# A change to a kernel

A Trainium2 kernel in raw Bass. Each change is traced through the code before it is run; then its result is given, and at the end why.

## The inputs

The reference program's inputs, by name, type and shape:

~~~text
x: float32 [8, 256, 256]
ctx_1024: float32 [8, 256, 256]
mask_Bx1xSxS2_if1: int32 [8, 1, 256, 256]
mask_BxSxS2_if1: int32 [8, 256, 256]
L0_xattn_wq: float32 [256, 256]
L0_xattn_bq: float32 [256]
L0_xattn_wk: float32 [256, 256]
L0_xattn_bk: float32 [256]
L0_xattn_wv: float32 [256, 256]
L0_xattn_bv: float32 [256]
L0_xattn_wo: float32 [256, 256]
L0_xattn_bo: float32 [256]
L0_ffn_W1: float32 [8, 256, 1024]
L0_ffn_b1: float32 [8, 1024]
L0_ffn_W2: float32 [8, 1024, 256]
L0_ffn_b2: float32 [8, 256]
L0_ffn_Wr: float32 [256, 8]
L0_ffn_br: float32 [8]
L1_ffn_w_gate: int32 [768, 256]
L1_ffn_w_up: int32 [768, 256]
L1_ffn_w_down: int32 [256, 768]
L2_xattn_Wq: float32 [256, 256]
L2_xattn_Wkv: float32 [512, 256]
L2_xattn_Wo: float32 [256, 256]
L2_ffn_Wg: float32 [256, 8]
L2_ffn_bg: float32 [8]
L2_ffn_W1: float32 [8, 256, 1024]
L2_ffn_b1: float32 [8, 1024]
L2_ffn_W2: float32 [8, 1024, 256]
L2_ffn_b2: float32 [8, 256]
L3_xattn_Wq: float32 [256, 256]
L3_xattn_bq: float32 [256]
L3_xattn_Wk: float32 [256, 256]
L3_xattn_bk: float32 [256]
L3_xattn_Wv: float32 [256, 256]
L3_xattn_bv: float32 [256]
L3_xattn_Wo: float32 [256, 256]
L3_xattn_bo: float32 [256]
L3_ffn_g_info: float32 [12, 2, 256]
L3_ffn_W_qkv: float32 [256, 768]
L3_ffn_W_proj: float32 [256, 256]
L3_ffn_b_proj: float32 [256]
~~~

## The kernel

This version passes the check below. Parts that the changes do not touch are left out, as marked.

~~~python
from contextlib import ExitStack
import numpy as np
import concourse.bass as bass
from concourse import mybir
F32 = mybir.dt.float32
BF16 = mybir.dt.bfloat16
I32 = mybir.dt.int32
U32 = mybir.dt.uint32
ALU = mybir.AluOpType
ACT = mybir.ActivationFunctionType
AX = mybir.AxisListType
P = 128
B, S, D = 8, 256, 256
TOK = B * S
NT = TOK // P
# ... lines 16 to 18 left out
EPS = 1e-5
# ... lines 20 to 28 left out
class Scope:
    def __init__(self, nc, name):
        self.nc, self.name, self.ctx, self.sems, self.blocks = nc, name, ExitStack(), [], ExitStack()
# ... lines 32 to 45 left out
    def sb(self, name, shape, dt=F32):
        return self.ctx.enter_context(self.nc.sbuf_tensor(f"{self.name}_{name}", shape, dt))
    def ps(self, name, shape, dt=F32):
        return self.ctx.enter_context(self.nc.psum_tensor(f"{self.name}_{name}", shape, dt))
    def sem(self, name):
        self.sems.append(self.ctx.enter_context(self.nc.semaphore(f"{self.name}_{name}")))
# ... lines 52 to 82 stand in the diff
        W = {n: s.sb(n, [P, DC, D]) for n in names}
        Bc = {n: s.sb(n, [P, DC]) for n in ("bq", "bk") if w.get(n) is not None}
        Br = {n: s.sb(n, [P, D]) for n in ("bv", "bo") if w.get(n) is not None}
        xn = s.sb("xn", [P, 2, QT, D])
# ... lines 87 to 120 left out
        if groups is not None:
# ... lines 122 to 130 left out
            m_zero = s.sem("m_zero")
# ... lines 132 to 137 stand in the diff
        psT = [s.ps(f"psT{i}", [P, 2, 2, P]) for i in range(2)]
# ... lines 139 to 144 left out
        w_in, x_norm = s.sem("w_in"), s.sem("x_norm")
# ... lines 146 to 160 left out
        n_w = len(W) + len(Bc) + len(Br) + (2 if rope is not None else 0) + (4 if groups is not None else 0)
# ... lines 162 to 173 left out
        block = s.block()
        @block.sync
        def _(sp):
            for n, t in W.items():
                sp.dma_start(t[:], w[n].rearrange("(c p) n -> p c n", p=P)).then_inc(w_in, 16)
            for n, t in list(Bc.items()) + list(Br.items()):
                sp.dma_start(t[:], w[n]).then_inc(w_in, 16)
            if groups is not None:
                for n, t in (("sel", rg_sel), ("own", rg_own), ("fold", rg_fold), ("one", rg_one)):
                    sp.dma_start(t[:], w[n]).then_inc(w_in, 16)
            if rope is not None:
                sp.dma_start(cosT[:], rope[0]).then_inc(w_in, 16)
                sp.dma_start(sinT[:], rope[1]).then_inc(w_in, 16)
# ... lines 187 to 449 left out
        def _(act):
            def read_q(b, p):
# ... lines 452 to 455 left out
                for c in range(DC):
                    if "bq" in Bc:
                        last = nc.scalar.activation(qf[:, p, c, :], at_q[:, c * S:c * S + S], ACT.Identity,
                                                    bias=bqs[:, c:c + 1], scale=scale)
# ... lines 460 to 489 left out
            def attend(b, p, prev, following):
                if topk is not None and not prev:
                    copy_scores(b, 0, prev)
                for n in range(STEPS):
# ... lines 494 to 507 left out
                    if topk is not None:
                        if n >= 2 or prev:
                            act.wait_ge(picked, STEPS * b + n - 1)
                        for e in range(2):
                            h = h0 + e
                            last = nc.scalar.activation(expd[:, n % 2, e, :], sc_sb[:, n % 4, e, :], ACT.Exp,
                                                        bias=nmax[:, qt, h:h + 1])
# ... lines 515 to 520 left out
                        for e in range(2):
                            h = h0 + e
                            last = nc.scalar.activation(rest[:, n % 2, e, :], left[:, n % 2, e, :], ACT.Exp,
                                                        bias=nmax[:, qt, h:h + 1])
# ... lines 525 to 527 left out
                        for e in range(2):
                            h = h0 + e
                            last = nc.scalar.activation(top_exp[:, e, :], top8[:, n % 2, e, :], ACT.Exp,
                                                        bias=nmax[:, qt, h:h + 1], accum_out=rsum[:, p, qt, h:h + 1])
# ... lines 532 to 535 left out
                    for e in range(2):
                        h = h0 + e
                        last = nc.scalar.activation(prob[:, n % 4, e, :], bank[n % 2][:, e * S:e * S + S], ACT.Exp,
                                                    bias=nmax[:, qt, h:h + 1], accum_out=rsum[:, p, qt, h:h + 1])
                    last.then_inc(exp_done, 1)
                    if groups is not None and n == 5:
# ... lines 542 to 547 stand in the diff
                act.wait_ge(bqs_set, 1)
            read_q(0, 0)
# ... lines 550 to 561 left out
        def _(dve):
# ... lines 563 to 569 left out
            def normalise(b, p, reuse):
                if reuse:
                    dve.wait_ge(xT_ps, b - 1)
                for t in range(QT):
                    last = nc.vector.tensor_scalar(xn[:, p, t, :], x[:, b * QT + t, :], mean[:, bass.ds(b * QT + t, 1)],
                                                   rstd[:, bass.ds(b * QT + t, 1)], ALU.subtract, ALU.mult)
                last.then_inc(x_norm, 1)
# ... lines 577 to 678 left out
            def registers_dve(b, p, n):
# ... lines 680 to 688 left out
                if n == 6:
                    dve.wait_ge(rg_exp, b + 1)
                    nc.vector.reciprocal(rg_inv[:], rg_sum[:]).then_inc(rg_step, 1)
# ... lines 692 to 707 left out
            def invert_sums(b, p, qt):
                dve.wait_ge(exp_done if topk is None else sum_done, STEPS * b + (qt + 1) * PER_QT)
                nc.vector.reciprocal(inv[:], rsum[:, p, qt, :]).then_inc(inv_set, 1)
# ... lines 711 to 719 left out
            def add_out(b, qt):
                dve.wait_ge(out_ps, QT * b + qt + 1)
                xt = x[:, b * QT + qt, :]
                if "bo" in Br:
                    nc.vector.tensor_tensor(obias[:], psX[:, D:2 * D], Br["bo"][:], ALU.add).then_inc(out_b, 1)
# ... lines 725 to 728 left out
            def attend(b, p, pair, prev, following):
                if following:
                    normalise(b + 1, 1 - p, prev)
                for n in range(STEPS):
# ... lines 733 to 754 left out
                    if following and n == 1:
# ... lines 756 to 761 stand in the diff
                nc.vector.tensor_copy(rg_two[:], rg_one[:]).then_inc(rg_mix, 1)
# ... lines 763 to 777 left out
def paired_attention(nc, name, x, ident, rstd, mean, evens, scale, w, o_at, ctxT=None, rope=None, groups=None):
    NQ, LATE = 4 * B, 5
    LAST = NQ + 11
    with Scope(nc, name) as s:
        W = {n: s.sb(n, [P, DC, D]) for n in ("wq", "wk", "wv", "wo")}
# ... lines 783 to 788 stand in the diff
        kvT = s.sb("kvT", [P, 2, DC, S]) if ctxT is not None else xnT
# ... lines 790 to 818 left out
        w_in, bqs_set, nmean_set, x_norm, bo_in, vd_one, nm_zero = (
            s.sem(n) for n in ("w_in", "bqs_set", "nmean_set", "x_norm", "bo_in", "vd_one", "nm_zero"))
# ... lines 821 to 829 left out
        n_w = 4 + len(Bc) + len(Br) + 1 + (2 if rope is not None else 0) + (4 if groups is not None else 0)
# ... lines 831 to 846 left out
        block = s.block()
        @block.sync
        def _(sp):
# ... lines 850 to 864 left out
            for n in ("wq", "wk", "wv"):
                sp.dma_start(W[n][:], w[n].rearrange("(c p) n -> p c n", p=P)).then_inc(w_in, 16)
# ... lines 867 to 869 left out
            sp.dma_start(even[:], evens).then_inc(w_in, 16)
            for n, t in list(Bc.items()) + list(Br.items()):
                sp.dma_start(t[:], w[n]).then_inc(w_in, 16)
            if groups is not None:
                for n, t in (("sel", rg_sel), ("own", rg_own), ("fold", rg_fold), ("one", rg_one)):
                    sp.dma_start(t[:], w[n]).then_inc(w_in, 16)
# ... lines 876 to 895 left out
        def _(pe):
# ... lines 897 to 1008 left out
            pe.wait_ge(w_in, 16 * n_w)
# ... lines 1010 to 1042 left out
                if groups is not None and t == 3 and b < B:
                    register_turns(b)
# ... lines 1045 to 1050 stand in the diff
                    n = b * QT + t
                    last = nc.gpsimd.tensor_scalar(xn[:, b % 2, t, :], x[:, n, :], nmean[:, n:n + 1], rstd[:, n:n + 1],
                                                   ALU.add, ALU.mult)
                last.then_inc(x_norm, 1)
                if "bo" in Br:
                    pool.wait_ge(x_norm, b + 1)
                    nc.gpsimd.tensor_tensor(x[:, b * QT:b * QT + QT, :], x[:, b * QT:b * QT + QT, :],
                                            Br["bo"][:].unsqueeze(1).to_broadcast([P, QT, D]), ALU.add).then_inc(bo_in, 1)
# ... lines 1059 to 1102 left out
            def normalise_out(y):
                b, c = y // 2, y % 2
                pool.wait_ge(inv_set, y + 1)
                if b >= 2 and c == 0:
                    pool.wait_ge(out_ps, b - 1)
# ... lines 1108 to 1118 stand in the diff
            q_parted(0)
# ... lines 1120 to 1132 left out
        def _(act):
# ... lines 1134 to 1141 left out
            def read_q(b):
# ... lines 1143 to 1148 left out
                if "bq" in Bc:
                    for c in range(DC):
                        last = nc.scalar.activation(qf[:, b % 2, c, :], src[:, c, :], ACT.Identity, bias=bqs[:, c:c + 1], scale=scale)
# ... lines 1152 to 1154 left out
            def read_k(b):
# ... lines 1156 to 1161 left out
                if "bk" in Bc:
                    for c in range(DC):
                        last = nc.scalar.activation(kf[:, b % 2, c, :], src[:, c, :], ACT.Identity, bias=Bc["bk"][:, c:c + 1], scale=1.0)
# ... lines 1165 to 1179 left out
            def register_exp(b):
                act.wait_ge(rg_max, b + 1)
                if b:
# ... lines 1183 to 1188 stand in the diff
                act.wait_ge(bqs_set, 1)
# ... lines 1190 to 1209 left out
        def _(dve):
            swap = [i ^ 1 for i in range(32)]
            def read_v(b):
# ... lines 1213 to 1219 left out
                if "bv" in Br:
                    for t in range(QT):
                        last = nc.vector.tensor_tensor(dst[:, t], src[:, t], Br["bv"][:].rearrange("p (h d) -> p h d", d=DK), ALU.add)
# ... lines 1223 to 1249 left out
            def invert(y):
# ... lines 1251 to 1253 left out
                nc.vector.reciprocal(rinv[:, y % 2, :], osum[:, y % 2, 1, :]).then_inc(inv_set, 1)
            def add_out(b):
# ... lines 1256 to 1258 left out
                else:
                    dve.wait_ge(x_norm, b + 1)
# ... lines 1261 to 1275 left out
            def register_probs(b):
# ... lines 1277 to 1279 left out
                nc.vector.reciprocal(rg_inv[:], rg_sum[:]).then_inc(rg_inv_set, 1)
# ... lines 1281 to 1305 left out
            def register_mix(b):
                dve.wait_ge(o_set, 2 * (b + 1))
# ... lines 1308 to 1313 stand in the diff
            dve.wait_ge(vd_one, 1)
            dve.wait_ge(w_in, 16 * n_w)
# ... lines 1316 to 1362 left out
class Counted:
    def __init__(self, sem):
        self.sem, self.base = sem, 0
def moe(nc, dma, name, k_top, x, ident, rstd, mean, c, wr, br, table, slots_x, slots_y):
# ... lines 1367 to 1369 left out
    with Scope(nc, name) as o:
        slot = o.sb("slot", [P, KT], U32)
        gate = o.sb("gate", [P, k_top, NT])
        widx = o.sb("widx", [P, NB], U32)
# ... lines 1374 to 1379 stand in the diff
            ex = s.sb("ex", [P, NT, E])
# ... lines 1381 to 1398 left out
            w_in, zero_set, zeroed, x_norm, t_done, t_read, l_done = (
                s.sem(n) for n in ("w_in", "zero_set", "zeroed", "x_norm", "t_done", "t_read", "l_done"))
# ... lines 1401 to 1406 left out
            def _(sp):
                sp.dma_start(wr_sb[:], wr.rearrange("(c p) e -> p c e", p=P)).then_inc(w_in, 16)
                sp.dma_start(br_sb[:], br).then_inc(w_in, 16)
                sp.wait_ge(zero_set, 1)
                for j in range(M):
                    sp.dma_start(slots_x[j * 2 * P:(j + 1) * 2 * P, :].rearrange("(p r) d -> p (r d)", r=2), zero[:])\
                        .then_inc(zeroed, 16)
                sp.dma_start(slots_x[2 * M * P:NB * P, :], zero[:, 0:D]).then_inc(zeroed, 16)
            @block.tensor
            def _(pe):
                pe.wait_ge(w_in, 32)
                for t in range(NT + 1):
                    if t < NT:
                        pe.wait_ge(x_norm, t + 1)
                        if t >= 2:
                            pe.wait_ge(t_read, t - 1)
                        for c_ in range(DC):
                            mm = nc.tensor.transpose(psT[t % 2][:, c_ * P:c_ * P + P], xn[:, t, c_ * P:c_ * P + P], ident[:])
                        mm.then_inc(t_done, 1)
                    if t >= 1:
                        u = t - 1
                        pe.wait_ge(t_read, u + 1)
                        for c_ in range(DC):
                            mm = nc.tensor.matmul(psL[:, u * E:u * E + E], xT[:, u % 2, c_, :], wr_sb[:, c_, :],
                                                  start=(c_ == 0), stop=(c_ == DC - 1))
                        mm.then_inc(l_done, 1)
                pe.wait_ge(hot_done, 1)
                hot_rows = hot[:].rearrange("p k t e -> p (k t e)")
                nc.tensor.matmul(psR[:, 0:KT * E], c["before"][:], hot_rows, start=True, stop=True)
                nc.tensor.matmul(psR[:, 256:256 + KT * E], c["ones"][:], hot_rows, start=True, stop=True)\
                    .then_inc(ranked, 1)
            @block.scalar
            def _(act):
                def read_t(t, k, again):
                    act.wait_ge(t_done, t + 1)
                    if again:
# ... lines 1443 to 1448 stand in the diff
                    for k in range(2):
                        read_t(i * 2 + k, k, True)
                act.wait_ge(exp_in, 1)
                if k_top == 1:
                    nc.scalar.activation(ex[:], lg2[:], ACT.Exp).then_inc(exp_out, 1)
                else:
                    nc.scalar.activation(ex[:, :, 0], lg2[:, :, 0], ACT.Exp).then_inc(exp_out, 1)
            @block.gpsimd
            def _(pool):
                pool.wait_ge(slot_done, 1)
                pool.wait_ge(x_norm, NT)
                pool.wait_ge(zeroed, 16 * (M + 1))
                for k in range(k_top):
                    for t in range(NT):
                        pool.indirect_dma_start(
                            out=slots_x, out_offset=bass.IndirectOffsetOnAxis(ap=slot[:, k * NT + t:k * NT + t + 1], axis=0),
                            in_=xn[:, t, :], in_offset=None).then_inc(scattered.sem, 16)
                pool.wait_ge(scattered.sem, scattered.base + 16 * KT)
            @block.vector
            def _(dve):
                n_steps = [0]
                def then(ins):
                    n_steps[0] += 1
# ... lines 1472 to 1480 stand in the diff
                for t in range(NT):
# ... lines 1482 to 1486 left out
                if k_top == 1:
                    nc.vector.tensor_tensor(lg2[:], lg[:], top[:, :, 0:1].to_broadcast([P, NT, E]),
                                            ALU.subtract).then_inc(exp_in, 1)
                else:
                    nc.vector.tensor_tensor(lg2[:, :, 0], top[:, :, 1], top[:, :, 0], ALU.subtract).then_inc(exp_in, 1)
# ... lines 1492 to 1500 left out
                if k_top == 1:
                    then(nc.vector.tensor_reduce(gsum[:], ex[:], AX.X, ALU.add))
                    then(nc.vector.reciprocal(gate[:, 0, :], gsum[:]))
                else:
                    then(nc.vector.tensor_scalar(gsum[:], ex[:, :, 0], 1.0, None, ALU.add))
                    then(nc.vector.reciprocal(gate[:, 0, :], gsum[:]))
# ... lines 1507 to 1516 left out
                then(nc.vector.tensor_tensor(first[:], nb_end[:], nb[:], ALU.subtract))
                then(nc.vector.tensor_scalar(first[:], first[:], float(P), None, ALU.mult))
                then(nc.vector.tensor_tensor(pos[:], incl[:], tot[:].rearrange("p n e -> p e n"), ALU.subtract))
# ... lines 1520 to 1535 left out
        with Scope(nc, f"{name}_ffn") as s:
# ... lines 1537 to 1545 left out
            idx_set, t_done, t_read, h_done, g_done, y_ps, y_done = (
                s.sem(n) for n in ("idx_set", "t_done", "t_read", "h_done", "g_done", "y_ps", "y_done"))
# ... lines 1548 to 1583 left out
            def _(sp):
                def load(j, p, again):
                    if again:
                        sp.wait_ge(t_done, j - 1)
                    sp.dma_start(xs[:, p, :], slots_x[bass.ds(j * P, P), :]).then_inc(x_in[p], 16)
                def store(j, p):
                    sp.wait_ge(y_done, j + 1)
                    sp.dma_start(slots_y[bass.ds(j * P, P), :], y[:, p, :]).then_inc(y_out[p], 16)
                load(0, 0, False)
                load(1, 1, False)
                load(2, 0, True)
                with sp.Fori(0, M - 1) as i:
                    for k in range(2):
                        load(i * 2 + k + 3, 1 - k, True)
                        store(i * 2 + k, k)
                for j in range(NB - 3, NB):
                    store(j, j % 2)
                sp.wait_ge(y_out[0], 16 * (M + 1))
                sp.wait_ge(y_out[1], 16 * M)
# ... lines 1603 to 1652 left out
            def _(act):
                def gelu(j, p, again):
                    if again:
                        act.wait_ge(y_ps, j - 1)
                    for f in range(FC):
                        if f % 4 == 0:
                            act.wait_ge(h_done, 2 * j + f // 4 + 1)
                        nc.scalar.activation(hT[:, p, f, :], psH[2 * p + f // 4][:, f % 4, :], ACT.Gelu,
                                             bias=wt1[:, p, ROW_B1 + f:ROW_B1 + f + 1]).then_inc(g_done, 1)
                gelu(0, 0, False)
                gelu(1, 1, False)
                with act.Fori(1, M) as i:
                    for k in range(2):
                        gelu(i * 2 + k, k, True)
                gelu(NB - 1, 0, True)
            @block.vector
            def _(dve):
                def read_t(j, p, again):
                    dve.wait_ge(t_done, j + 1)
# ... lines 1672 to 1698 left out
        with Scope(nc, f"{name}_back") as s:
# ... lines 1700 to 1704 left out
            def _(pool):
                for t in range(NT):
                    for k in range(k_top):
                        n = k * NT + t
                        pool.indirect_dma_start(out=yb[:, n, :], out_offset=None, in_=slots_y,
                                                in_offset=bass.IndirectOffsetOnAxis(ap=slot[:, n:n + 1], axis=0))\
                            .then_inc(back[t].sem, 16)
            @block.vector
            def _(dve):
                for k in range(k_top):
                    for t in range(NT):
                        if k == 0:
                            dve.wait_ge(back[t].sem, back[t].base + 16 * k_top)
                        else:
                            dve.wait_ge(added, t + 1)
                        nc.vector.scalar_tensor_tensor(out=x[:, t, :], in0=yb[:, k * NT + t, :], scalar=gate[:, k, t:t + 1],
                                                       in1=x[:, t, :], op0=ALU.mult, op1=ALU.add).then_inc(added, 1)
# ... lines 1722 to 1729 left out
def alignment(nc, x, ident, rstd, mean, consts, ctx, ctxT, dist):
    with Scope(nc, "dtw") as s:
# ... lines 1732 to 1737 stand in the diff
        bb = s.sb("bb", [P, 2, S])
# ... lines 1739 to 1751 left out
        du, side, on = d, (xn, xsq), xm2
# ... lines 1753 to 1757 left out
        ends_ps = psE[:, 0:2 * QT * B].rearrange("p (k q b) -> p k q b", k=2, q=QT)
# ... lines 1759 to 1766 stand in the diff
        col_set = s.sem("col_set")
# ... lines 1768 to 1771 left out
        block = s.block()
        @block.sync
        def _(sp):
            def load(b):
                if b >= 4:
                    sp.wait_ge(d_ps, b - 3)
# ... lines 1778 to 1785 left out
            for b in range(B):
                if b >= 1 and b + 3 < B:
                    load(b + 3)
                sp.wait_ge(dd_done, b + 1)
# ... lines 1790 to 1800 left out
        def _(pe):
            def turn(b):
                pe.wait_ge(x_norm, b + 1)
                if b >= 2:
                    pe.wait_ge(m2_done, b - 1)
                    pe.wait_ge(sq_done, b - 1)
# ... lines 1807 to 1810 left out
                mm.then_inc(t_done, 1)
            def distances(b):
                pe.wait_ge(a_in[b % 4], 16 * (b // 4 + 1))
                pe.wait_ge(m2_done, b + 1)
                if b >= 2:
                    pe.wait_ge(d2_done, b - 1)
# ... lines 1817 to 1820 left out
                mm.then_inc(d_ps, 1)
                pe.wait_ge(sq_done, b + 1)
                if b >= 2:
                    pe.wait_ge(b_read, b - 1)
# ... lines 1825 to 1827 left out
                mm.then_inc(b_ps, 1)
# ... lines 1829 to 1855 left out
            for b in range(B):
# ... lines 1857 to 1862 left out
                                              ctx_sb[:, b * QT + q, :], start=(q == 0), stop=(q == QT - 1))
# ... lines 1864 to 1872 stand in the diff
                    n = b * QT + t
                    ins = nc.gpsimd.tensor_scalar(xn[:, b % 2, t, :], x[:, n, :], nmean[:, n:n + 1], rstd[:, n:n + 1],
                                                  ALU.add, ALU.mult)
                ins.then_inc(x_norm, 1)
                if b == 1:
                    nc.gpsimd.memset(d[:], 0.0).then_inc(pad_set, 1)
                if b == 3:
                    nc.gpsimd.memset(r[:], BIG).then_inc(corner, 1)
            pool.wait_ge(corner, 1)
            nc.gpsimd.memset(r[0:B, 0, 1:2], 0.0).then_inc(corner, 1)
            for t in (left, dg, uz):
                nc.gpsimd.memset(t[:, :, 0:1], 0.0).then_inc(col_set, 1)
            nc.gpsimd.memset(v[:, :, 0:1], 0.0).then_inc(col_set, 1)
            nc.gpsimd.memset(entry[:, CH - 1:CH], TOP - S + 0.5).then_inc(col_set, 1)
        @block.scalar
        def _(act):
            def squares(b):
                act.wait_ge(t_done, b + 1)
                act.wait_ge(m2_done, b + 1)
                if b >= 2:
                    act.wait_ge(b_ps, b - 1)
                nc.scalar.activation(xsq[:, b % 2, :, :].rearrange("p c n -> p (c n)"), psT[b % 2][:], ACT.Square)\
                    .then_inc(sq_done, 1)
            def row_norms(b):
                act.wait_ge(b_ps, b + 1)
                if b >= 2:
                    act.wait_ge(d2_done, b - 1)
                nc.scalar.activation(bb[:, b % 2, :], psB[b % 2][:, 0:S], ACT.Copy).then_inc(b_read, 1)
            def roots(b):
                act.wait_ge(d2_done, b + 1)
# ... lines 1903 to 1908 stand in the diff
                if b < B:
                    for t in range(QT):
                        n = b * QT + t
                        if n >= 2:
                            act.wait_ge(aa_done, n - 1)
                        nc.scalar.activation(junk[:, n % 2, :], ctx_sb[:, n, :], ACT.Square,
                                             accum_out=aa[:, n:n + 1]).then_inc(aa_done, 1)
# ... lines 1916 to 1918 left out
                if b:
                    roots(b - 1)
            act.wait_ge(corner, 2)
            for t in range(LAG, SLOTS):
                act.wait_ge(moved, t - LAG + 1)
                nc.scalar.activation(r[:, 0, 2 + t:3 + t], psS[t % 2][:, 0:1], ACT.Identity,
                                     bias=consts["outside"][:, 0:1], scale=1.0).then_inc(passed, 1)
            act.wait_ge(e_read, 1)
            for b in range(B):
                if b >= 2:
                    act.wait_ge(laid, b - 1)
                for q in range(QT):
                    for k, sign in enumerate((-4.0, 4.0)):
                        ins = nc.scalar.activation(side[k][:, b % 2, q, :], consts["down"][:], ACT.Relu, bias=ends[:, k, q, b:b + 1],
# ... lines 1933 to 1935 left out
        def _(dve):
            def minus_two(b):
                dve.wait_ge(t_done, b + 1)
                if b >= 2:
                    dve.wait_ge(d_ps, b - 1)
                nc.vector.tensor_scalar(xm2[:, b % 2, :, :].rearrange("p c n -> p (c n)"), psT[b % 2][:], -2.0, None,
                                        ALU.mult).then_inc(m2_done, 1)
            def squared(b):
                dve.wait_ge(d_ps, b + 1)
                dve.wait_ge(b_read, b + 1)
                dve.wait_ge(aa_done, QT * (b + 1))
                if b >= 2:
                    dve.wait_ge(dd_out[b % 2], 16 * (b // 2))
                for t in range(QT):
                    n = b * QT + t
                    ins = nc.vector.scalar_tensor_tensor(out=d2[:, b % 2, t, :], in0=psD[b % 2][:, t, :], scalar=aa[:, n:n + 1],
                                                         in1=bb[:, b % 2, :], op0=ALU.add, op1=ALU.add)
                ins.then_inc(d2_done, 1)
            minus_two(0)
            for b in range(B):
                if b + 1 < B:
                    minus_two(b + 1)
# ... lines 1958 to 1973 left out
            done = [0]
            def then(ins):
                done[0] += 1
                ins.then_inc(chain, 1)
                dve.wait_ge(chain, done[0])
# ... lines 1979 to 1998 left out
            nc.vector.tensor_tensor(dv[:], exits[:, 1:], exits[:, 0:SLOTS], ALU.subtract).then_inc(row_set, 1)
# ... lines 2000 to 2037 left out
def gated_ffn(nc, name, x, ident, rstd, mean, w_gate, w_up, w_down):
    with Scope(nc, name) as s:
        raw = {n: s.sb(f"raw_{n}", sh, I32) for n, sh in (("g", [P, DC, HID]), ("u", [P, DC, HID]), ("d", [P, HC, D]))}
# ... lines 2041 to 2046 stand in the diff
        w_in = [s.sem(f"w_in{n}") for n in "gud"]
        w_set, x_norm, t_done, t_read, gu_done, silu_done, h_done, y_ps, x_done = (
            s.sem(n) for n in ("w_set", "x_norm", "t_done", "t_read", "gu_done", "silu_done", "h_done", "y_ps", "x_done"))
# ... lines 2050 to 2052 left out
        block = s.block()
        @block.sync
        def _(sp):
            for q, (n, src) in enumerate((("g", w_gate), ("u", w_up), ("d", w_down))):
                sp.dma_start(raw[n][:], src.rearrange("(c p) n -> p c n", p=P)).then_inc(w_in[q], 16)
        @block.tensor
        def _(pe):
            def up(b, p, again):
                pe.wait_ge(x_norm, b + 1)
                pe.wait_ge(t_read, b)
                for c in range(DC):
                    for t in range(QT):
                        mm = nc.tensor.transpose(psT[:, c * S + t * P:c * S + t * P + P], xn[:, p, t, c * P:c * P + P], ident[:])
                mm.then_inc(t_done, 1)
# ... lines 2067 to 2100 left out
        def _(act):
            def silu(b, p, again):
                for q in range(G):
                    k = par(b, p, q)
                    act.wait_ge(gu_done, G * b + q + 1)
# ... lines 2106 to 2111 stand in the diff
                for k in range(2):
                    silu(i * 2 + k, k, True)
        @block.vector
        def _(dve):
            def normalise(b, p, again):
                if again:
                    dve.wait_ge(t_done, b - 1)
                for t in range(QT):
                    ins = nc.vector.tensor_scalar(xn[:, p, t, :], x[:, b * QT + t, :], mean[:, bass.ds(b * QT + t, 1)],
                                                  rstd[:, bass.ds(b * QT + t, 1)], ALU.subtract, ALU.mult)
                ins.then_inc(x_norm, 1)
            def hidden(b, p, again):
                dve.wait_ge(t_done, b + 1)
# ... lines 2125 to 2134 left out
            def add(b):
# ... lines 2136 to 2143 stand in the diff
                nc.vector.tensor_scalar(W[n][:].rearrange("p c n -> p (c n)"), raw[n][:].rearrange("p c n -> p (c n)"),
# ... lines 2145 to 2162 left out
def find_groups(nc, name, x, ident, rstd, mean, wq, qg, regs, flags):
    with Scope(nc, name) as s:
        wq_sb, g_sb, reg = s.sb("wq", [P, DC, D]), s.sb("g", [P, H, DK]), s.sb("reg", [P, NT])
        xn, xT = s.sb("xn", [P, 2, D]), s.sb("xT", [P, 2, DC, P])
# ... lines 2167 to 2171 left out
        sim, t1 = s.sb("sim", [P, NT]), s.sb("t1", [P, NT])
# ... lines 2173 to 2178 stand in the diff
        (w_in, x_norm, t_done, t_read, q_ps, q_read, step, g_in, g_out, n_in, n_out, e_in, e_out, c_done, f_done, r_done,
         stored) = (s.sem(n) for n in ("w_in", "x_norm", "t_done", "t_read", "q_ps", "q_read", "step", "g_in", "g_out",
                                       "n_in", "n_out", "e_in", "e_out", "c_done", "f_done", "r_done", "stored"))
        block = s.block()
        @block.sync
        def _(sp):
            sp.dma_start(wq_sb[:], wq.rearrange("(c p) n -> p c n", p=P)).then_inc(w_in, 16)
            sp.dma_start(g_sb[:], qg.rearrange("p (h d) -> p h d", h=H)).then_inc(w_in, 16)
            sp.dma_start(reg[:], regs).then_inc(w_in, 16)
            sp.wait_ge(r_done, 1)
            sp.dma_start(flags.rearrange("f (t p) -> (f t) p", p=P), rows[:]).then_inc(stored, 16)
            sp.wait_ge(stored, 16)
        @block.tensor
        def _(pe):
            pe.wait_ge(w_in, 48)
            def tile(t, k, again):
                pe.wait_ge(x_norm, t + 1)
                if again:
                    pe.wait_ge(t_read, t - 1)
                for c in range(DC):
                    mm = nc.tensor.transpose(psT[k][:, c * P:c * P + P], xn[:, k, c * P:c * P + P], ident[:])
                mm.then_inc(t_done, 1)
                pe.wait_ge(t_read, t + 1)
                if again:
                    pe.wait_ge(q_read, t - 1)
                for c in range(DC):
                    mm = nc.tensor.matmul(psQ[k][:, 0:D], xT[:, k, c, :], wq_sb[:, c, :], start=(c == 0), stop=(c == DC - 1))
                mm.then_inc(q_ps, 1)
            tile(0, 0, False)
            tile(1, 1, False)
            with pe.Fori(1, NT // 2) as i:
                for k in range(2):
                    tile(i * 2 + k, k, True)
            pe.wait_ge(c_done, 1)
# ... lines 2213 to 2218 stand in the diff
                for k in range(2):
                    act.wait_ge(q_ps, i * 2 + k + 1)
                    nc.scalar.activation(q[:, i * 2 + k, :], psQ[k][:, 0:D], ACT.Copy).then_inc(q_read, 1)
            act.wait_ge(n_in, 1)
            nc.scalar.activation(root[:], n2[:], ACT.Sqrt).then_inc(n_out, 1)
        @block.gpsimd
        def _(pool):
            pool.wait_ge(e_in, 1)
            nc.gpsimd.partition_all_reduce(ends_all[:], ends[:], P, bass.bass_isa.ReduceOp.max).then_inc(e_out, 1)
        @block.vector
        def _(dve):
            n = [0]
            def then(ins):
# ... lines 2232 to 2237 stand in the diff
            dve.wait_ge(g_out, 1)
            then(nc.vector.reciprocal(gr[:], gs[:]))
            then(nc.vector.tensor_tensor(gq[:], g_sb[:], gr[:].unsqueeze(2).to_broadcast([P, H, DK]), ALU.mult))
            def tile(t, k, again):
                if again:
                    dve.wait_ge(t_done, t - 1)
                nc.vector.tensor_scalar(xn[:, k, :], x[:, t, :], mean[:, bass.ds(t, 1)], rstd[:, bass.ds(t, 1)],
                                        ALU.subtract, ALU.mult).then_inc(x_norm, 1)
                dve.wait_ge(t_done, t + 1)
# ... lines 2247 to 2265 left out
            then(nc.vector.reciprocal(root[:], root[:]))
# ... lines 2267 to 2276 left out
            then(nc.vector.reciprocal(inv[:], span[:]))
# ... lines 2278 to 2282 left out
            then(nc.vector.tensor_tensor(t1[:], col[:, 0, :], reg[:], ALU.subtract))
# ... lines 2284 to 2286 left out
def program(nc, t, out):
    with Scope(nc, "all") as s:
        x = s.sb("x", [P, NT, D])
        ident = s.sb("ident", [P, P])
        rstd, mean = s.sb("rstd", [P, NT]), s.sb("mean", [P, NT])
        parts_at = nc.dram_tensor("parts_at", (2, 2, 3, D, S), BF16, kind="Internal").ap()
        consts = {"before": s.sb("before", [P, P]), "ones": s.sb("ones", [P, P]), "iota": s.sb("iota", [P, S]),
                  "lane": s.sb("lane", [P, 1]), "down": s.sb("down", [P, S]), "shift": s.sb("shift", [P, P]),
                  "outside": s.sb("outside", [P, 1]), "chunk_of": s.sb("chunk_of", [P, P]), "chunk_is": s.sb("chunk_is", [P, CH]),
                  "batch_of": s.sb("batch_of", [P, B]), "batch_rows": s.sb("batch_rows", [B, P])}
# ... lines 2297 to 2302 left out
        with Scope(nc, "start") as s0:
# ... lines 2304 to 2306 left out
            def _(sp):
                sp.dma_start(x[:], t["x"].rearrange("b (t p) d -> p (b t) d", p=P)).then_inc(loaded, 16)
                sp.dma_start(ident[:], t["c_ident"]).then_inc(loaded, 16)
                for n, a in consts.items():
                    sp.dma_start(a[:], t[f"c_{n}"]).then_inc(loaded, 16)
# ... lines 2312 to 2339 stand in the diff
        w.update({k: t[f"c_rg_{k}"] for k in ("sel", "own", "fold", "one")})
        paired_attention(nc, "l3f", x, ident, rstd, mean, t["c_even"], DK ** -0.5, w, o_at, groups=flags)
        with Scope(nc, "end") as s1:
# ... lines 2343 to 2345 left out
            def _(sp):
                sp.dma_start(out.rearrange("b (t p) d -> p (b t) d", p=P), x[:]).then_inc(stored, 16)
                sp.wait_ge(stored, 16)
# ... lines 2349 to 2432 left out
~~~

## The check

Each version is built for the chip and then run in the instruction-level simulator with its race detector on. The run must end, and the outputs must be finite and agree with the reference within bounds. A version can fail by a data race, a semaphore race, a deadlock, NaN or inf, wrong values, a read of memory that it has not written, or a refusal by the build. The simulator fills memory that was never written with NaN and refuses most reads of bytes that still belong to an earlier tile.

## Change 1, to the kernel above

~~~diff
--- before.py
+++ after.py
@@ -52,31 +52,37 @@
         return self.sems[-1]
     def block(self):
         return self.blocks.enter_context(self.nc.Block())
-def layernorm_stats(nc, x, rstd, mean, name):
-    with Scope(nc, f"{name}_ln") as s:
-        st = s.sb("st", [P, NT, 6])
-        mv = s.sb("mv", [P, NT, 2])
-        std = s.sb("std", [P, NT])
-        epst = s.sb("eps", [P, 1])
-        eps_set, stats, moments, rooted, done = (s.sem(n) for n in ("eps_set", "stats", "moments", "rooted", "done"))
-        block = s.block()
-        @block.vector
-        def _(dve):
-            nc.vector.memset(epst[:], EPS).then_inc(eps_set, 1)
-            for t in range(NT):
-                nc.vector.bn_stats(st[:, t, :], x[:, t, :]).then_inc(stats, 1)
-            dve.wait_ge(stats, NT)
-            for t in range(NT):
-                nc.vector.bn_aggr(mv[:, t, :], st[:, t, :]).then_inc(moments, 1)
-            dve.wait_ge(moments, NT)
-            nc.vector.tensor_copy(mean[:], mv[:, :, 0])
-            dve.wait_ge(rooted, 1)
-            nc.vector.reciprocal(rstd[:], std[:]).then_inc(done, 1)
-        @block.scalar
-        def _(act):
-            act.wait_ge(eps_set, 1)
-            act.wait_ge(moments, NT)
-            nc.scalar.activation(std[:], mv[:, :, 1], ACT.Sqrt, bias=epst[:, 0:1]).then_inc(rooted, 1)
+class RowStats:
+    FIRST = 4
+    def __init__(self, s, nc, x, rstd, mean, negative=False):
+        self.nc, self.x, self.rstd, self.mean, self.negative = nc, x, rstd, mean, negative
+        self.st, self.mv, self.std = s.sb("ln_st", [P, NT, 6]), s.sb("ln_mv", [P, NT, 2]), s.sb("ln_std", [P, NT])
+        self.epst, self.warm = s.sb("ln_eps", [P, 1]), s.sb("ln_warm", [P, 1])
+        self.eps_set, self.stats_set, self.moments_set, self.rooted, self.done = (
+            s.sem(f"ln_{n}") for n in ("eps_set", "stats_set", "moments_set", "rooted", "done"))
+    def tiles(self, g):
+        return ((0, self.FIRST), (self.FIRST, NT))[g]
+    def moments(self, dve, g):
+        nc, (a, z) = self.nc, self.tiles(g)
+        if g == 0:
+            nc.vector.memset(self.epst[:], EPS).then_inc(self.eps_set, 1)
+        for t in range(a, z):
+            nc.vector.bn_stats(self.st[:, t, :], self.x[:, t, :]).then_inc(self.stats_set, 1)
+        dve.wait_ge(self.stats_set, z)
+        for t in range(a, z):
+            nc.vector.bn_aggr(self.mv[:, t, :], self.st[:, t, :]).then_inc(self.moments_set, 1)
+        dve.wait_ge(self.moments_set, z)
+        nc.vector.tensor_scalar(self.mean[:, a:z], self.mv[:, a:z, 0], -1.0 if self.negative else 1.0, None, ALU.mult)
+        dve.wait_ge(self.rooted, g + 1)
+        nc.vector.reciprocal(self.rstd[:, a:z], self.std[:, a:z]).then_inc(self.done, 1)
+    def roots(self, act):
+        nc = self.nc
+        act.wait_ge(self.eps_set, 1)
+        nc.scalar.activation(self.warm[:], self.epst[:], ACT.Sqrt)
+        for g in range(2):
+            a, z = self.tiles(g)
+            act.wait_ge(self.moments_set, z)
+            nc.scalar.activation(self.std[:, a:z], self.mv[:, a:z, 1], ACT.Sqrt, bias=self.epst[:, 0:1]).then_inc(self.rooted, 1)
 def attention(nc, name, x, ident, rstd, mean, scale, w, parts_at, ctxT=None, rope=None, topk=None, groups=None):
     with Scope(nc, name) as s:
         names = ["wq", "wk", "wv", "wo"] + (["wq_swap", "wk_swap"] if rope is not None else [])
@@ -132,6 +138,7 @@
             (rg_step, rg_set, rg_sc, rg_max, rg_exp, rg_prob, rg_tr, rg_read, rg_pv, rg_cut, rg_sum_ps, rg_mix) = (
                 s.sem(n) for n in ("rg_step", "rg_set", "rg_sc", "rg_max", "rg_exp", "rg_prob", "rg_tr", "rg_read",
                                    "rg_pv", "rg_cut", "rg_sum_ps", "rg_mix"))
+        stats = RowStats(s, nc, x, rstd, mean)
         bqs = s.sb("bqs", [P, DC]) if "bq" in Bc else None
         obias = s.sb("obias", [P, D]) if "bo" in Br else None
         bank = [s.ps(f"bank{g}", [P, 512]) for g in range(4)]
@@ -542,6 +549,7 @@
                         act.wait_ge(rg_max, b + 1)
                         nc.scalar.activation(rg_e[:], psX[0:RG, 0:S], ACT.Exp, bias=rg_nmax[:, 0:1],
                                              accum_out=rg_sum[:, 0:1]).then_inc(rg_exp, 1)
+            stats.roots(act)
             if "bq" in Bc:
                 act.wait_ge(w_in, 16 * n_w)
                 nc.scalar.activation(bqs[:], Bc["bq"][:], ACT.Copy, scale=scale).then_inc(bqs_set, 1)
@@ -756,6 +764,9 @@
                         read_mask(b + 1, 1 - p, pair + p)
                     if following and n - 1 in made_at:
                         read_product(b + 1, 1 - p, made[made_at.index(n - 1)], prev)
+            stats.moments(dve, 0)
+            stats.moments(dve, 1)
+            dve.wait_ge(stats.done, 2)
             dve.wait_ge(w_in, 16 * n_w)
             dve.wait_ge(vp_zero, 2)
             if groups is not None:
@@ -783,6 +794,7 @@
         Bc = {n: s.sb(n, [P, DC]) for n in ("bq", "bk") if w.get(n) is not None}
         Br = {n: s.sb(n, [P, D]) for n in ("bv", "bo") if w.get(n) is not None}
         nmean = s.sb("nmean", [P, NT])
+        stats = RowStats(s, nc, x, rstd, nmean, negative=True) if groups is None else None
         even = s.sb("even", [P, 4])
         xn = s.sb("xn", [P, 2, QT, D])
         xnT = s.sb("xnT", [P, 2, DC, S])
@@ -1045,6 +1057,8 @@
         @block.gpsimd
         def _(pool):
             def normalise(b):
+                if stats is not None and b in (0, 2):
+                    pool.wait_ge(stats.done, 1 if b < 2 else 2)
                 if b >= 2:
                     pool.wait_ge(xT_ps, b - 1)
                 for t in range(QT):
@@ -1108,11 +1122,14 @@
                 nc.gpsimd.tensor_tensor(oT[:, b % 2, c, :], osum[:, y % 2, 0, :], rinv[:, y % 2, :], ALU.mult).then_inc(o_set, 1)
             if groups is not None:
                 nc.gpsimd.memset(mrow[:, 0, :, :].rearrange("p e n -> p (e n)"), 0.0).then_inc(m_zero, 1)
-            nc.gpsimd.tensor_scalar(nmean[:], mean[:], -1.0, 0.0, ALU.mult, ALU.add).then_inc(nmean_set, 1)
-            pool.wait_ge(nmean_set, 1)
-            pool.wait_ge(w_in, 16 * n_w)
+            if stats is None:
+                nc.gpsimd.tensor_scalar(nmean[:], mean[:], -1.0, 0.0, ALU.mult, ALU.add).then_inc(nmean_set, 1)
+                pool.wait_ge(nmean_set, 1)
+            if "bo" in Br:
+                pool.wait_ge(w_in, 16 * n_w)
             normalise(0)
             normalise(1)
+            pool.wait_ge(w_in, 16 * n_w)
             nc.gpsimd.memset(nm[:].rearrange("p b q c n -> p (b q c n)"), 0.0).then_inc(nm_zero, 1)
             if groups is not None:
                 pool.wait_ge(m_in, 16 * 17)
@@ -1183,6 +1200,8 @@
                     act.wait_ge(rg_prob, b)
                 nc.scalar.activation(rg_e[:], bank_of("rs", b)[0:RG, 0, :], ACT.Exp, bias=rg_nmax[:, 0:1],
                                      accum_out=rg_sum[:, 0:1]).then_inc(rg_exp, 1)
+            if stats is not None:
+                stats.roots(act)
             act.wait_ge(w_in, 16 * n_w)
             if "bq" in Bc:
                 nc.scalar.activation(bqs[:], Bc["bq"][:], ACT.Copy, scale=scale).then_inc(bqs_set, 1)
@@ -1308,6 +1327,9 @@
                 dve.wait_ge(rg_half, b + 1)
                 nc.vector.scalar_tensor_tensor(out=oT[:, b % 2, :, 0:REG], in0=oT[:, b % 2, :, 0:REG], scalar=0.5, in1=rg_x[:, b % 3, :, :],
                                                op0=ALU.mult, op1=ALU.add).then_inc(oT_done, 1)
+            if stats is not None:
+                stats.moments(dve, 0)
+                stats.moments(dve, 1)
             if groups is not None:
                 nc.vector.memset(mrow[:, 1, :, :].rearrange("p e n -> p (e n)"), 0.0).then_inc(m_zero, 1)
             nc.vector.memset(vd[:].rearrange("p b k h m -> p (b k h m)"), 1.0).then_inc(vd_one, 1)
@@ -1374,6 +1396,7 @@
         with Scope(nc, f"{name}_route") as s:
             wr_sb, br_sb = s.sb("wr", [P, DC, E]), s.sb("br", [P, E])
             zero = s.sb("zero", [P, 2 * D])
+            stats = RowStats(s, nc, x, rstd, mean)
             xn = s.sb("xn", [P, NT, D])
             xT = s.sb("xT", [P, 2, DC, P])
             lg = s.sb("lg", [P, NT, E])
@@ -1443,6 +1466,7 @@
                         act.wait_ge(l_done, t - 1)
                     nc.scalar.activation(xT[:, k, :, :].rearrange("p c n -> p (c n)"), psT[k][:, 0:D], ACT.Copy)\
                         .then_inc(t_read, 1)
+                stats.roots(act)
                 read_t(0, 0, False)
                 read_t(1, 1, False)
                 with act.Fori(1, NT // 2) as i:
@@ -1472,9 +1496,12 @@
                     ins.then_inc(step, 1)
                     dve.wait_ge(step, n_steps[0])
                 nc.vector.memset(zero[:], 0.0).then_inc(zero_set, 1)
-                for t in range(NT):
-                    nc.vector.tensor_scalar(xn[:, t, :], x[:, t, :], mean[:, t:t + 1], rstd[:, t:t + 1],
-                                            ALU.subtract, ALU.mult).then_inc(x_norm, 1)
+                for g in range(2):
+                    stats.moments(dve, g)
+                    dve.wait_ge(stats.done, g + 1)
+                    for t in range(*stats.tiles(g)):
+                        nc.vector.tensor_scalar(xn[:, t, :], x[:, t, :], mean[:, t:t + 1], rstd[:, t:t + 1],
+                                                ALU.subtract, ALU.mult).then_inc(x_norm, 1)
                 dve.wait_ge(l_done, NT)
                 then(nc.vector.tensor_tensor(lg[:], psL[:, 0:NT * E].rearrange("p (t e) -> p t e", e=E),
                                              br_sb[:].unsqueeze(1).to_broadcast([P, NT, E]), ALU.add))
@@ -1732,6 +1759,7 @@
         ctx_sb = s.sb("ctx", [P, NT, D])
         aa = s.sb("aa", [P, NT])
         nmean = s.sb("nmean", [P, NT])
+        stats = RowStats(s, nc, x, rstd, nmean, negative=True)
         xn = s.sb("xn", [P, 2, QT, D])
         xm2, xsq = s.sb("xm2", [P, 2, DC, S]), s.sb("xsq", [P, 2, DC, S])
         aT = s.sb("aT", [P, 4, DC, S])
@@ -1759,8 +1787,8 @@
         ctx_in, tab_in = s.sem("ctx_in"), s.sem("tab_in")
         a_in, dd_out = [s.sem(f"a_in{p}") for p in range(4)], [s.sem(f"dd_out{p}") for p in range(2)]
         d_first, d_second = [s.sem(f"d_first{k}") for k in range(KB)], s.sem("d_second")
-        nmean_set, x_norm, t_done, m2_done, sq_done, b_ps, b_read, d_ps, d2_done, cut, dd_done, aa_done = (
-            s.sem(n) for n in ("nmean_set", "x_norm", "t_done", "m2_done", "sq_done", "b_ps", "b_read", "d_ps",
+        x_norm, t_done, m2_done, sq_done, b_ps, b_read, d_ps, d2_done, cut, dd_done, aa_done = (
+            s.sem(n) for n in ("x_norm", "t_done", "m2_done", "sq_done", "b_ps", "b_read", "d_ps",
                                "d2_done", "cut", "dd_done", "aa_done"))
         corner, pad_set, near_set, step, moved, passed = (
             s.sem(n) for n in ("corner", "pad_set", "near_set", "step", "moved", "passed"))
@@ -1864,9 +1892,9 @@
                 mm.then_inc(spread, 1)
         @block.gpsimd
         def _(pool):
-            nc.gpsimd.tensor_scalar(nmean[:], mean[:], -1.0, 0.0, ALU.mult, ALU.add).then_inc(nmean_set, 1)
-            pool.wait_ge(nmean_set, 1)
             for b in range(B):
+                if b in (0, 2):
+                    pool.wait_ge(stats.done, 1 if b < 2 else 2)
                 if b >= 2:
                     pool.wait_ge(t_done, b - 1)
                 for t in range(QT):
@@ -1903,6 +1931,7 @@
                 nc.scalar.activation(d2[:, b % 2, :, :], d2[:, b % 2, :, :], ACT.Relu).then_inc(cut, 1)
                 act.wait_ge(cut, b + 1)
                 nc.scalar.activation(d2[:, b % 2, :, :], d2[:, b % 2, :, :], ACT.Sqrt).then_inc(dd_done, 1)
+            stats.roots(act)
             squares(0)
             act.wait_ge(ctx_in, 16)
             for b in range(B + 1):
@@ -2041,6 +2070,7 @@
         W = {n: s.sb(f"w_{n}", list(t.shape)) for n, t in raw.items()}
         xn, xnT = s.sb("xn", [P, 2, QT, D]), s.sb("xnT", [P, 2, DC, S])
         act_g = s.sb("act_g", [P, 2, 2 * S])
+        stats = RowStats(s, nc, x, rstd, mean)
         hT = s.sb("hT", [P, 2, HC, S])
         psT, psY = s.ps("psT", [P, 512]), s.ps("psY", [P, QT, D])
         psG, psU = [s.ps(f"psG{i}", [P, 512]) for i in range(2)], [s.ps(f"psU{i}", [P, 512]) for i in range(2)]
@@ -2106,6 +2136,7 @@
                     if again or q >= 2:
                         act.wait_ge(h_done, G * b + q - 1)
                     nc.scalar.activation(act_g[:, k, :], psG[k][:], ACT.Silu).then_inc(silu_done, 1)
+            stats.roots(act)
             silu(0, 0, False)
             silu(1, 1, True)
             with act.Fori(1, B // 2) as i:
@@ -2136,8 +2167,12 @@
                 dve.wait_ge(y_ps, b + 1)
                 nc.vector.tensor_tensor(x[:, bass.ds(b * QT, QT), :], psY[:], x[:, bass.ds(b * QT, QT), :], ALU.add)\
                     .then_inc(x_done, 1)
+            stats.moments(dve, 0)
+            dve.wait_ge(stats.done, 1)
             normalise(0, 0, False)
             normalise(1, 1, False)
+            stats.moments(dve, 1)
+            dve.wait_ge(stats.done, 2)
             for q, n in enumerate("gud"):
                 dve.wait_ge(w_in[q], 16)
                 k_ = W[n].shape[1] * W[n].shape[2]
@@ -2173,6 +2208,7 @@
         ends, ends_all = s.sb("ends", [P, 2]), s.sb("ends_all", [P, 2])
         span, inv = s.sb("span", [P, 1]), s.sb("inv", [P, 1])
         col = s.sb("col", [P, 4, NT])
+        stats = RowStats(s, nc, x, rstd, mean)
         rows = s.sb("rows", [4 * NT, P])
         psT, psQ = [s.ps(f"psT{i}", [P, 512]) for i in range(2)], [s.ps(f"psQ{i}", [P, 512]) for i in range(2)]
         psF = s.ps("psF", [P, P])
@@ -2213,6 +2249,7 @@
             nc.tensor.transpose(psF[0:4 * NT, :], col[:].rearrange("p f t -> p (f t)"), ident[:]).then_inc(f_done, 1)
         @block.scalar
         def _(act):
+            stats.roots(act)
             act.wait_ge(g_in, 1)
             nc.scalar.activation(gs[:], gn[:], ACT.Sqrt).then_inc(g_out, 1)
             with act.Fori(0, NT // 2) as i:
@@ -2232,6 +2269,9 @@
                 n[0] += 1
                 ins.then_inc(step, 1)
                 dve.wait_ge(step, n[0])
+            stats.moments(dve, 0)
+            stats.moments(dve, 1)
+            dve.wait_ge(stats.done, 2)
             dve.wait_ge(w_in, 48)
             then(nc.vector.tensor_tensor(g2[:], g_sb[:], g_sb[:], ALU.mult))
             nc.vector.tensor_reduce(gn[:], g2[:], AX.X, ALU.add).then_inc(g_in, 1)
@@ -2312,28 +2352,20 @@
                 sp.wait_ge(loaded, 32 + 16 * len(consts))
         def weights(pre, names):
             return {k: t[f"{pre}{n}"] for k, n in names.items()}
-        layernorm_stats(nc, x, rstd, mean, "l0a")
         o_at = nc.dram_tensor("o_at", (2 * B, P, 2 * S), F32, kind="Internal").ap()
         paired_attention(nc, "l0a", x, ident, rstd, mean, t["c_even"], DK ** -0.5,
                          weights("L0_", {k: k for k in ("wq", "wk", "wv", "wo", "bq", "bk", "bv", "bo")}), o_at, ctxT=t["ctxT"])
-        layernorm_stats(nc, x, rstd, mean, "l0f")
         moe(nc, dma, "l0f", 1, x, ident, rstd, mean, consts, t["L0_wr"], t["L0_br"], (t["L0_table1"], t["L0_table2"]), slots_x, slots_y)
-        layernorm_stats(nc, x, rstd, mean, "l1a")
         dist = nc.dram_tensor("dist", (B, S, S), F32, kind="Internal").ap()
         alignment(nc, x, ident, rstd, mean, {**consts, "down_at": t["c_down_at"]}, t["ctx"], t["ctxT"], dist)
-        layernorm_stats(nc, x, rstd, mean, "l1f")
         gated_ffn(nc, "l1f", x, ident, rstd, mean, t["L1_gate"], t["L1_up"], t["L1_down"])
-        layernorm_stats(nc, x, rstd, mean, "l2a")
         paired_attention(nc, "l2a", x, ident, rstd, mean, t["c_even"], 1.0,
                          weights("L2_", {k: k for k in ("wq", "wk", "wv", "wo")}), o_at, ctxT=t["ctxT"],
                          rope=(t["c_cos"], t["c_sin"]))
-        layernorm_stats(nc, x, rstd, mean, "l2f")
         moe(nc, dma, "l2f", 2, x, ident, rstd, mean, consts, t["L2_wr"], t["L2_br"], (t["L2_table1"], t["L2_table2"]), slots_x, slots_y)
-        layernorm_stats(nc, x, rstd, mean, "l3a")
         attention(nc, "l3a", x, ident, rstd, mean, DK ** -0.5,
                   weights("L3_", {k: k for k in ("wq", "wk", "wv", "wo", "bq", "bk", "bv", "bo")}), parts_at, ctxT=t["ctxT"],
                   topk=t["mask"])
-        layernorm_stats(nc, x, rstd, mean, "l3f")
         flags = nc.dram_tensor("flags", (4, TOK), F32, kind="Internal").ap()
         find_groups(nc, "l3g", x, ident, rstd, mean, t["L3f_wq"], t["L3f_guide"], t["c_reg"], flags)
         w = weights("L3f_", {k: k for k in ("wq", "wk", "wv", "wo", "bo")})
~~~

### Trace

1. Hunks in order.
- `layernorm_stats` goes and `RowStats` comes. It brings buffers `ln_st`, `ln_mv`, `ln_std`, `ln_eps`, `ln_warm`, five semaphores, and the emitters `moments` (DVE) and `roots` (ACT). Groups are tiles 0..3 and 4..15.
- `attention`: an object, `stats.roots(act)`, two `moments`, a wait `stats.done` 2.
- `paired_attention`: an object with negated mean into `nmean` when `groups is None`; pool waits `stats.done` at b=0 and b=2; the old `nmean` fill becomes conditional; the pool's `w_in` wait moves; `roots` on ACT; `moments` on DVE.
- `moe`: an object, `roots`, and a two-group loop on DVE.
- `alignment`: an object, `nmean_set` removed, pool waits on `stats.done`, `roots` on ACT.
- `gated_ffn`: an object, `roots`, `moments` before and after the first two `normalise` calls.
- `find_groups`: an object, `roots`, two `moments`, a wait.
- `program`: all eight `layernorm_stats` calls removed.

2. `RowStats` itself, g=0. DVE sets `epst` and raises `eps_set` to 1, runs four `bn_stats`, waits `stats_set` 4, runs four `bn_aggr`, waits `moments_set` 4. ACT waits `eps_set` 1, warms, waits `moments_set` 4, writes `std[:, 0:4]`, raises `rooted` to 1. DVE then writes `rstd[:, 0:4]` and `done` is 1. For g=1, `z` is 16, so the waits are `stats_set` 16, `moments_set` 16, `rooted` 2, and `done` reaches 2. Each wait value is the full count issued by then, by one engine. The `mean` write carries no increment of its own but precedes the `reciprocal` that carries `done` on the same queue; the Trainium skill's PSUM page calls the VectorE queue strict FIFO. Its VectorE page warns that a same-engine read after write needs a semaphore: mean is read only after a wait on `done`, and `st` and `mv` only after their waits. This protocol needs both halves, one on DVE and one on ACT, in every scope that uses it.

3. Operands. `tensor_scalar` with `-1.0` or `1.0`, `None`, `ALU.mult` reads SBUF fp32 and writes SBUF fp32. `warm` is written once and never read; its source `epst` is covered by `act.wait_ge(self.eps_set, 1)`. The buffers cost 384 + 128 + 64 + 4 + 4 = 584 bytes a partition before padding, a small growth; the total per scope cannot be formed from the printed lines.

4. `paired_attention`, l0a. Can the bias add `x[:, b*QT:b*QT+QT, :]` on the pool overwrite tiles that `bn_stats` still reads? With QT = S/P = 2, b=0 and b=1 touch tiles 0..3. Pool waits `stats.done` 1, which follows the reads of 0..3. Group 1 reads 4..15, disjoint. At b=2 the pool waits 2, after all statistics. That overlap is ordered. `nmean[:, 0:4]` and `rstd[:, 0:4]` are also ready at 1. With `bo`, `pool.wait_ge(w_in, 16 * n_w)` still precedes the read of `Br["bo"]`; without it, `normalise` reads no weight, and the full wait stands before the `nm` memset. DVE reaches `moments` before `dve.wait_ge(vd_one, 1)`, and ACT reaches `roots` before its `w_in` wait, so neither half is blocked by the other.

5. `paired_attention`, l3f, has `groups=flags`, so `stats` is None. Who writes `mean` and `rstd` there? `find_groups` runs just before on the same `x`, with `moments` 0 and 1 into `mean` un-negated, and the kept pool line negates it. Supplied.

6. `moe`. DVE runs g=0, waits `done` 1, normalises 0..3, then g=1 and 4..15. ACT runs all of `roots` before `read_t(0, 0, False)`. DVE group 1 waits on another engine only for `rooted` 2, which ACT gives without needing PE. No cycle: `x_norm` reaches 16 and PE proceeds.

7. `alignment`, each half in turn. Pool, first trip b=0: `pool.wait_ge(stats.done, 1 if b < 2 else 2)`, so it needs `done` >= 1 before its first `tensor_scalar` and first `x_norm`. ACT: `stats.roots(act)` opens with `act.wait_ge(self.eps_set, 1)`. Who raises `eps_set` and `done`? Only `moments`, on DVE. Is it called here? The printed DVE body defines `minus_two` and `squared`, then runs `minus_two(0)`, then `for b in range(B)`. No `stats.moments` stands there, and no hunk touches the DVE block. The hunk headers settle even the left-out lines: `-1903 / +1931` starts 28 lines ahead and adds one line, `stats.roots(act)`; the next hunk is `-2041 / +2070`, 29 ahead. Nothing was added in between. The old code cannot call a method of an object that did not exist before, so no unseen line in that range supplies it.

8. Following it through. `eps_set` stays 0, so ACT stops at its first wait. `done` stays 0, so the pool stops at b=0. `x_norm` stays 0, so PE stops at `pe.wait_ge(x_norm, b + 1)` in `turn(0)`. `t_done` stays 0, so DVE stops in `minus_two(0)` at `dve.wait_ge(t_done, b + 1)`. SP may issue its early loads but then waits `dd_done` 1, raised by `roots(0)` on ACT, which is blocked. All five are stuck whatever the timing. Stale counts from an earlier scope do not feed this object: its semaphores are made in this scope by `s.sem`, and a reset of them stands in left-out `Scope` lines.

9. The remaining places. `gated_ffn`: `normalise(0)` and `normalise(1)` read tiles 0..3 after `done` 1; tiles 4 and up follow `done` 2, and ACT finishes `roots` before `silu`. `attention`: DVE waits 2 before any normalise. `find_groups`: `roots` precedes the `g_in` wait, and DVE runs `moments` before producing `g_in`, so no circular wait. All three have both halves.

10. Weighing. The scopes run before `alignment` (l0a and the first `moe`) show no ordering gap in the printed lines. In `alignment` the ACT half and the consumer's waits were added while the DVE producer is absent and the old producer call was removed. The stall is certain on every schedule, before the missing values could be read. The forecast is a hang in the l1 alignment phase.

Verdict before the run: it deadlocks (chance of passing: 2 in 100).

### Result

The version deadlocked.

~~~text
DeadlockException: Deadlock detected!
simulate(): machine quiescent with 31 timeline(s) still parked — deadlock:
  core 0 I-3805: parked on SemWait { wait: SyncWait { sync_type: semaphore, id: 239, ant_name: Some("dtw_dd_done"), wait_mode: sem_ge_imm, wait_value: Some(1), wait_reg: None }, receive_overhead_ns: 0 }
  core 0 I-3866: parked on SemWait { wait: SyncWait { sync_type: semaphore, id: 230, ant_name: Some("dtw_x_norm"), wait_mode: sem_ge_imm, wait_value: Some(1), wait_reg: None }, receive_overhead_ns: 29 }
  core 0 I-4970: parked on SemWait { wait: SyncWait { sync_type: semaphore, id: 204, ant_name: Some("dtw_ln_done"), wait_mode: sem_ge_imm, wait_value: Some(1), wait_reg: None }, receive_overhead_ns: 35 }
[cut]
~~~

## Trying a fix

Step 7 found it. The parked waits on `dtw_ln_done` and `dtw_x_norm` at 1 and on `dtw_dd_done` at 1 are step 8's chain; the message is cut after three. A repair must supply both `moments` groups on DVE before `minus_two(0)`; every other `RowStats` scope has its two halves.

~~~diff
--- before.py
+++ after.py
@@ -1981,4 +1981,6 @@
                                                          in1=bb[:, b % 2, :], op0=ALU.add, op1=ALU.add)
                 ins.then_inc(d2_done, 1)
+            stats.moments(dve, 0)
+            stats.moments(dve, 1)
             minus_two(0)
             for b in range(B):
~~~

DVE now raises `eps_set`, `stats_set`, `moments_set` and `done`; ACT answers with `rooted` 1 and 2 before `squares(0)`, so no cycle forms. The pool reads tiles 0 to 3 after `done` 1 and the rest after 2. DVE never reads `nmean`, so it needs no wait on `done` there. No buffer or semaphore is added. The remaining risk is a fault in the later phases, which the deadlock kept from running; their printed waits look sound. Chance of passing: 90 in 100.

The patched version passed the check.

The passing run confirms that the missing DVE half was the fault, and the check found no second fault in the later phases; the patched version was not run on a chip. The patch cures it and keeps the change whole. The try's sentence that both `moments` groups must stand before `minus_two(0)` is too strict: through PE and the pool `minus_two(0)` needs only `done` 1, which group 0 raises, so group 1 could stand after it. The forecast's "DVE never reads `nmean`" rests partly on left-out lines.

## Why change 1 failed

The rule comes from the code: a wait for at least a count needs an increment that some engine issues, and here `moments` and `roots`, each of which waits for counts that the other raises, are called separately. Before the change, `layernorm_stats` held the DVE and the ACT body in one function, so one call supplied both.

A chip would hang too (not run). The Trainium skill's page on debugging hangs names unsatisfiable semaphore waits as a usual cause.

The trace in hindsight. The trace's forecast was right, and by the real cause. Step 7 decided it: it asked who raises `eps_set` and `done`, and used the hunk offsets (28 ahead, one line added, then 29) to rule out an unseen call. That count recomputes correctly, as do the 584 bytes, tiles 0..3 and 4..15, and the eight removed calls. Step 8 left the clearing of semaphores between scopes to left-out `Scope` lines; the parked wait on `dtw_ln_done` 1 shows that no stale count met it. The space total per scope, left open in step 3, did not stop the build. The pass of the patched version bears out what steps 4, 5, 6 and 9 found in the other scopes, each of which has both halves where it makes the object.

To carry over. When a shared prologue is split into per-engine methods that each scope must call, check in every scope that creates the object that each of these methods is called, on its engine and before that engine's first wait that depends on the counts it raises.
